# A change to a kernel

A Trainium2 kernel in raw Bass. Each change is traced through the code before it is run; then its result is given, and at the end why.

## The inputs

From the reference program:

~~~python
kernel_name = 'mk_seq_postln_d1_jaxref_r4_2d740a'
_drawn_inputs = setup_inputs
def setup_inputs(seed: int=0):
    np.random.seed(seed)
    _w = jnp.asarray
    def _L0_attn_setup():
        import jax, jax.numpy as jnp
        import numpy as np
        B, T, C = (2, 512, 512)
        NH, NKV, HD = (16, 8, 64)
        SOFTCAP = 50.0
        ROPE_BASE = 10000.0
        def _rotate_half(x):
            x1, x2 = (x[..., :x.shape[-1] // 2], x[..., x.shape[-1] // 2:])
            return jnp.concatenate((-x2, x1), axis=-1)
        def _rope_cos_sin(t, head_dim, dtype):
            inv_freq = 1.0 / ROPE_BASE ** (jnp.arange(0, head_dim, 2, dtype=jnp.int32).astype(jnp.float32) / head_dim)
            pos = jnp.arange(t, dtype=jnp.float32)
            freqs = pos[:, None] * inv_freq[None, :]
            emb = jnp.concatenate((freqs, freqs), axis=-1)
            return (jnp.cos(emb).astype(dtype)[None, None], jnp.sin(emb).astype(dtype)[None, None])
        key = jax.random.key(seed)
        ks = jax.random.split(key, 5)
        s = 0.02
        return {'X': jax.random.normal(ks[0], (B, T, C), dtype=jnp.float32), 'Wq': jax.random.normal(ks[1], (C, NH * HD), dtype=jnp.float32) * s, 'Wk': jax.random.normal(ks[2], (C, NKV * HD), dtype=jnp.float32) * s, 'Wv': jax.random.normal(ks[3], (C, NKV * HD), dtype=jnp.float32) * s, 'Wo': jax.random.normal(ks[4], (NH * HD, C), dtype=jnp.float32) * s}
    _L0_attn_in = _L0_attn_setup()
    def _L0_ffn_setup():
        import jax, jax.numpy as jnp
        import numpy as np
        EPS = 1e-07
        def per_token_quant_int8(x, eps=EPS):
            absmax = jnp.max(jnp.abs(x), axis=-1, keepdims=True)
            scale = jnp.maximum(absmax, eps) / 127.0
            q = jnp.clip(jnp.round(x / scale), -128, 127).astype(jnp.int8)
            return (q, scale)
        key = jax.random.key(seed)
        k1, k2, k3, k4 = jax.random.split(key, 4)
        B, S, IN, OUT = (4, 1024, 512, 512)
        x = jax.random.normal(k1, (B, S, IN), dtype=jnp.float32)
        weight = jax.random.randint(k2, (OUT, IN), -127, 128, dtype=jnp.int32).astype(jnp.int8)
        w_scale = jax.random.uniform(k3, (OUT, 1), dtype=jnp.float32) * 0.01 + 0.0001
        bias = jax.random.normal(k4, (OUT,), dtype=jnp.float32)
        return {'x': x, 'weight': weight, 'w_scale': w_scale, 'bias': bias}
    _L0_ffn_in = _L0_ffn_setup()
    _d = {'L0_attn_X': _L0_attn_in['X'], 'L0_attn_Wq': _L0_attn_in['Wq'], 'L0_attn_Wk': _L0_attn_in['Wk'], 'L0_attn_Wv': _L0_attn_in['Wv'], 'L0_attn_Wo': _L0_attn_in['Wo'], 'L0_ffn_weight': _L0_ffn_in['weight'], 'L0_ffn_w_scale': _L0_ffn_in['w_scale'], 'L0_ffn_bias': _L0_ffn_in['bias']}
    _x0 = _d['L0_attn_X']
    _d['L0_attn_X'] = jax.random.normal(jax.random.fold_in(jax.random.key(seed), 1), (4, 1024, 512), dtype=_x0.dtype)
    del _x0
    return _d
def setup_inputs(seed=0):
    import zlib
    import numpy as np
    out = dict(_drawn_inputs(seed))
    spreads = {}
    factors = {'L0_attn_Wq': 8.0, 'L0_attn_Wk': 8.0}
    for name, (base, spread) in spreads.items():
        noise = np.random.default_rng([zlib.crc32(name.encode()), seed]).standard_normal(out[name].shape)
        drawn = base * np.exp(spread * noise) if base else spread * noise
        out[name] = jnp.asarray(drawn.astype(out[name].dtype))
    for name, factor in factors.items():
        out[name] = (out[name] * factor).astype(out[name].dtype)
    return out
~~~

## The kernel

This version passes the check below. Parts that the changes do not touch are left out, as marked.

~~~python
from contextlib import ExitStack
import numpy as np
import concourse.bass as bass
from concourse import mybir
ALU = mybir.AluOpType
ACT = mybir.ActivationFunctionType
F32 = mybir.dt.float32
F32R = mybir.dt.float32r
BF16 = mybir.dt.bfloat16
F16 = mybir.dt.float16
I8 = mybir.dt.int8
I32 = mybir.dt.int32
AX_X = mybir.AxisListType.X
P = 128
NH, NKV, HD = 16, 8, 64
SOFTCAP = 50.0
SCORE_SCALE = 256.0 ** -0.5
ROPE_BASE = 10000.0
QUANT_EPS, LN_EPS = 1e-7, 1e-5
ROUND = 12582912.0
def attention_block(
    nc: bass.Bass,
# ... lines 23 to 34 left out
):
    B, T, C = X.shape
    NT = T // P
    KC = C // P
    REP = NH // NKV
    KO = NH * HD // P
    G = 4
    GQ = T // G
    HT = T // 2
    UB = 4
    U = UB * B
    XU = 4
    XW = T // XU
    ONE = HD
    VJ = HD + 1
    V_LO = NKV * VJ
    VW = V_LO + NKV * HD
    assert (T, C, REP, HD, KC, NT) == (1024, 512, 2, 64, 4, 8)
    def whole(c):
        return [[(c, kt)] for kt in range(2 * c + 1)]
    SCORE_BANKS = whole(0) + [[(0, 1), (1, 3)]] + whole(1) + whole(2) + [[(2, 5), (3, 7)]] + whole(3)
    NS = len(SCORE_BANKS) // 2
    NB = NKV * NS
    def strips(s):
        found = []
        for i in range(2):
            for n, (c, kt) in enumerate(SCORE_BANKS[2 * s + i]):
                late = kt == 2 * c + 1
                found.append((c, kt, i * 512 + n * GQ, c * GQ + late * P, P if late else GQ))
        return found
    def diagonals(s):
        found = []
        for i in range(2):
            for n, (c, kt) in enumerate(SCORE_BANKS[2 * s + i]):
                if kt == 2 * c:
                    found.append((i * 512, 2, GQ))
                elif kt == 2 * c + 1 and n == 0:
                    found.append((i * 512, 4, P))
        return found
    LAST_TILE = [max(s for s in range(NS) if any(f[0] == c for f in strips(s))) for c in range(G)]
    MASKS = [len(diagonals(s)) for s in range(NS)]
    LAG = 3
    PRING = LAG + 1
    HRING = LAG
    XRING = 2
    FRING = 3
    YRING = 3
    UW = 3 * 2 * KC * P
    w_scratch = nc.dram_tensor("w_scratch", [P, UB * UW], F32, kind="Internal").ap()
    wv_scratch = nc.dram_tensor("wv_scratch", [P, 2 * KC * C], F32, kind="Internal").ap()
    wo_scratch = nc.dram_tensor("wo_scratch", [P, 2 * KO * C], F32, kind="Internal").ap()
    y_scratch = nc.dram_tensor("y_scratch", [G, VJ, KO, REP * GQ], F32, kind="Internal").ap()
    r_scratch = nc.dram_tensor("r_scratch", [2, G, KO * REP * GQ], F32, kind="Internal").ap()
# ... lines 88 to 90 left out
    with ExitStack() as ctx:
        place = {}
        def sb(name, shape, dt=F32):
            place[name] = (nc.sbuf_base + 31) // 32 * 32
            return ctx.enter_context(nc.sbuf_tensor(name, shape, dt))
        def over(name, base, shape, dt, skip=0):
            return nc.alloc_sbuf_tensor_at(name, shape, dt, offset=place[base] + skip)
        def sem(name):
            return ctx.enter_context(nc.semaphore(name))
        KB = 1024
# ... lines 101 to 104 left out
        wo = over("wo", "qk", [P, 2, KO, C], F32R, skip=32 * KB)
# ... lines 106 to 134 left out
        x_in = sb("x_in", [P, XRING, C])
# ... lines 136 to 159 left out
        FFN_BLOCK = (2, 4, 5)
        q_big = blocks[:, 3, :]
        ps = ctx.enter_context(nc.psum_tensor("ps", [P, 8, 512], F32))
        SPREAD_BANK, PV_BANK, PROJ_BANK = 2, 4, 6
# ... lines 164 to 197 left out
        wo_lo_loaded = sem("wo_lo_loaded")
# ... lines 199 to 214 left out
        scored = sem("scored")
# ... lines 216 to 221 left out
        sums_kept = sem("sums_kept")
# ... lines 223 to 263 left out
        def rows_upto(b, t):
            return b * NT + t + 1
        def parts_upto(b, u):
            return b * XU + u + 1
        def chunks_upto(m, x):
            return 3 * m + x + 1
        def scores_upto(b, g):
            return b * NB + g + 1
        def groups_upto(b, j, c):
            return (b * NKV + j) * G + c + 1
        def masks_upto(b, g):
            j, s = divmod(g, NS)
            return (b * NKV + j) * sum(MASKS) + sum(MASKS[:s + 1])
        def stores_upto(b, t):
            s = t % FRING
            return 16 * (b * len(range(s, NT, FRING)) + t // FRING + 1)
        def k_puts_upto(m):
            return 32 * (m // 2 + 1)
        def q_puts_upto(m):
            return 64 * (m // 2 + 1)
        def divs_upto(b, c):
            return b * G + c + 1
        def bias_upto(b):
            return 16 * (min(b, B - 2) + 1)
        def unit_scored(m):
            return scores_upto(m // UB, (m % UB + 1) * 2 * NS - 1)
        def place_of(m, x):
            return (3 * m + x) % 2
        def wait_put(eng, m, x):
            for i in range(2):
                if x == 0:
                    eng.wait_ge(k_put[m % 2][i], k_puts_upto(m))
                else:
                    eng.wait_ge(q_put[m % 2][x - 1][i], q_puts_upto(m))
        def prob_place(g):
            return (g + 3) % PRING
        def hi_place(g):
            return (g + 2) % HRING
        def y_place(t):
            return (t + 1) % YRING
        def ring_upto(b, t, ring):
            return 16 * (b * len(range(t % ring, NT, ring)) + t // ring + 1)
        def between(m, x):
            return m == 0
        def chunk_bank(m, x):
            return (0, 2, PV_BANK)[x] if between(m, x) else PROJ_BANK
        def v_bank(b, t):
            return (PROJ_BANK + t % 2) if b == 0 or t < 2 or t >= NT - 2 else t % 2
        def rows_at(t):
            return 32 * (t % 2)
        def spread_bank(b, t):
            return PROJ_BANK if (b, t) == (B - 1, 0) else SPREAD_BANK
        def row_tile(t):
            return z[:, t % 2, :] if t % 4 >= 2 else blocks[:, t % 4, :]
        def ffn_tile(t):
            return last_tiles[:, t % 2, :] if t >= NT - 2 else blocks[:, FFN_BLOCK[t % FRING], :]
        def chunk_at(b, u, s, steps):
            m = UB * b + u + 1
            if s in steps and m < U and not between(m, steps.index(s)):
                return m, steps.index(s)
            return None
        def turns(b, u, *steps):
            return tuple(s + (2, 1, 1)[x] for x, s in enumerate(steps)) if u == UB - 1 else \
                tuple(s + 1 for s in steps) if b >= 1 and u == 0 else steps
        def at_end(b, u, s):
            return b >= 1 and u == 0 and s < 2
        def part_at(u, s):
            return {(2, 15): 0, (2, 16): 1, (2, 17): 2, (3, 0): 3}.get((u, s))
        def group_in(b, g):
            if g <= LAG:
                return None
            j, s = divmod(g - LAG - 1, NS)
            return (j, LAST_TILE.index(s)) if s in LAST_TILE else None
        def v_high(t):
            return v[:, t, 0:V_LO].rearrange("p (j e) -> p j e", e=VJ)[:, :, 0:HD]
        def raw_q_half(m, x):
            raw = raw_q1 if m else raw_q0
            return raw[:, :, :].rearrange("p k (h x d) -> p k h x d", x=2, d=HD // 2)[:, :, :, x, :]
        def raw_k_half(m, x):
            raw = raw_k1 if m else raw_k0
            return raw[:, :, :].rearrange("p k (h x d) -> p k h x d", x=2, d=HD // 2)[:, :, :, x, :]
        def k_half(w, x):
            return w_ring[:, 0, w, :, x * HD:(x + 1) * HD].rearrange("p k (h d) -> p k h d", h=2)
        def q_half(w, x):
            return w_ring[:, 1 + x, w, :, :].rearrange("p k (h d) -> p k h d", h=4)
        def put(eng, m, x):
            eng.wait_ge(rope_lo, chunks_upto(m, x))
            if m == 0:
                eng.wait_ge(wk_lo_done, 1)
                eng.wait_ge(wq_lo_done, 1)
            if m == 1:
                eng.wait_ge(wo_stored, 32)
            if m >= 2:
                eng.wait_ge(scored, unit_scored(m - 2))
            if m % UB == 1 and m > 1:
                eng.wait_ge(o_done, rows_upto(m // UB - 1, NT - 1))
            buf = qk[:, m % 2, :, :, :]
            parts = work_r[:, place_of(m, x), :, :].bitcast(F32)
            for i in range(2):
                if x == 0:
                    for half in range(2):
                        src = parts[64 * half + 32 * i:64 * half + 32 * (i + 1)].rearrange("p a t -> p (a t)")
                        eng.dma_start(buf[64 * half:64 * (half + 1), i, 2:4, :].rearrange("p a t -> p (a t)").bitcast(F32),
                                      src.unsqueeze(1).broadcast_to([32, 2, 2 * T])).then_inc(k_put[m % 2][i], 16)
                else:
                    cols = slice((x - 1) * HT, x * HT)
                    for r in range(REP):
                        h = REP * i + r
                        for half in range(2):
                            eng.dma_start(buf[64 * half:64 * (half + 1), i, r, cols].bitcast(F32),
                                          parts[32 * h:32 * (h + 1), :, half * HT:(half + 1) * HT]
                                          ).then_inc(q_put[m % 2][x - 1][i], 16)
        block = ctx.enter_context(nc.Block())
        @block.sync
        def _(sp):
            def load_x_turned(b, u):
                sp.dma_start(x_raw[:, :, u * XW:(u + 1) * XW], x_cols[b, u]).then_inc(xT_loaded[u], 16)
            def load_x(b, t):
                if t >= XRING:
                    sp.wait_ge(x1_done, rows_upto(b, t - XRING))
                sp.dma_start(x_in[:, t % XRING, :], x_rows[b, t]).then_inc(x_loaded[t % XRING], 16)
            def load_y(b, t):
                if t >= YRING:
                    sp.wait_ge(o_done, rows_upto(b, t - YRING))
                for h in range(REP):
                    n0 = h * GQ + t % 2 * P
                    sp.dma_start(y_raw[h * HD:(h + 1) * HD, y_place(t), :, :], y_scratch[t // 2, 0:HD, :, n0:n0 + P]
                                 ).then_inc(y_loaded[t % YRING], 16)
            def load_div(b, c):
                n = groups_upto(b, NKV - 1, c)
                sp.wait_ge(sums_put[0], 16 * ((n + 1) // 2))
                sp.wait_ge(sums_put[1], 16 * (n // 2))
                sp.dma_start(div[:, c, :], y_scratch[c, ONE].rearrange("j n -> (j n)").rearrange("(p n) -> p n", p=P)
                             ).then_inc(div_loaded[c], 16)
            def store_inverse(b, c):
                sp.wait_ge(inverse_lo, divs_upto(b, c))
                for part in range(2):
                    sp.dma_start(r_scratch[part, c].rearrange("(p n) -> p n", p=P),
                                 inverse[:, part, :].bitcast(F32)).then_inc(div_stored[c], 16)
            def load_rows(b, t):
                sp.wait_ge(div_stored[t // 2], 32 * (b + 1))
                if t >= 2:
                    sp.wait_ge(rows_spread, rows_upto(b, t - 2))
                for part in range(2):
                    r0 = rows_at(t) + REP * part
                    sp.dma_start(rows[r0:r0 + REP, :].rearrange("h (k n) -> h k n", k=KO).bitcast(F32),
                                 r_scratch[part, t // 2].rearrange("(k h t n) -> t h k n", k=KO, h=REP, t=2)[t % 2]
                                 ).then_inc(rows_loaded[t % 2], 16)
            def ask_wk(m):
                if m >= 1:
                    sp.wait_ge(wk_hi_done, m)
                if m >= 2:
                    sp.wait_ge(wq_lo_done, m)
                sp.dma_start((raw_k1 if m else raw_k0)[:, :, :],
                             Wk.rearrange("(k p) n -> p k n", p=P)[:, :, m * P:(m + 1) * P]).then_inc(wk_raw_in, 16)
            def ask_wq(m):
                if m >= 1:
                    sp.wait_ge(wk_lo_done, m + 1)
                    sp.wait_ge(wq_hi_done, m)
                sp.dma_start((raw_q1 if m else raw_q0)[:, :, :],
                             Wq.rearrange("(k p) n -> p k n", p=P)[:, :, 2 * m * P:2 * (m + 1) * P]
                             ).then_inc(wq_raw_in, 16)
            def keep_wk(m):
                sp.wait_ge(wk_lo_done, m + 1)
                sp.dma_start(w_scratch[:, m * UW:m * UW + UW // 3],
                             w_ring[:, 0, :, :, :].rearrange("p w k n -> p (w k n)").bitcast(F32)).then_inc(wk_kept, 16)
            def keep_wq(m):
                sp.wait_ge(wq_lo_done, m + 1)
                sp.dma_start(w_scratch[:, m * UW + UW // 3:(m + 1) * UW],
                             w_ring[:, 1:3, :, :, :].rearrange("p x w k n -> p (x w k n)").bitcast(F32)
                             ).then_inc(wq_kept, 16)
            def load_wk(m):
                u = m % UB
                if m < 2 * UB:
                    sp.wait_ge(wk_kept, 16 * UB)
                sp.dma_start(w_ring[:, 0, :, :, :].rearrange("p w k n -> p (w k n)").bitcast(F32),
                             w_scratch[:, u * UW:u * UW + UW // 3]).then_inc(wk_loaded, 16)
            def load_wq(m):
                u = m % UB
                if m < 2 * UB:
                    sp.wait_ge(wq_kept, 16 * UB)
                sp.dma_start(w_ring[:, 1:3, :, :, :].rearrange("p x w k n -> p (x w k n)").bitcast(F32),
                             w_scratch[:, u * UW + UW // 3:(u + 1) * UW]).then_inc(wq_loaded, 16)
            def load_wv(b, part):
                if b == 1:
                    sp.wait_ge(wv_stored, 16)
                    sp.wait_ge(wq_lo_done, UB)
                else:
                    sp.wait_ge(x2_done, rows_upto(b - 2, NT - 1))
                cols = slice(part * KC * C // 2, (part + 1) * KC * C // 2)
                sp.dma_start(w_v[:, :, :, :].rearrange("p w k n -> p (w k n)")[:, cols].bitcast(F32),
                             wv_scratch[:, cols]).then_inc(wv_loaded, 16)
            def put_sums(b, j, c):
                n = groups_upto(b, j, c)
                slot = (n - 1) % 2
                sp.wait_ge(sums_kept, n)
                if b >= 1 and (j, c) == (0, 0):
                    for s in range(YRING):
                        sp.wait_ge(y_loaded[s], 2 * ring_upto(b - 1, NT - 1 - (NT - 1 - s) % YRING, YRING))
                    for d in div_loaded:
                        sp.wait_ge(d, 16 * b)
                sp.dma_start(y_scratch[c, :, j, :], sums[0:VJ, slot, :]).then_inc(sums_put[slot], 16)
# ... lines 466 to 493 left out
            sp.wait_ge(wo_hi_done, 4)
            sp.dma_start(wo_scratch[:, 0:KO * C], wo[:, 0, :, :].rearrange("p k n -> p (k n)").bitcast(F32)
                         ).then_inc(wo_stored, 16)
            sp.wait_ge(wo_lo_done, 4)
            sp.dma_start(wo_scratch[:, KO * C:2 * KO * C], wo[:, 1, :, :].rearrange("p k n -> p (k n)").bitcast(F32)
                         ).then_inc(wo_stored, 16)
            for b in range(B):
                last = min(UB * b + UB, U - 1)
                for u in range(UB):
                    m = UB * b + u + 1
                    for s in range(2 * NS):
                        g = u * 2 * NS + s
                        if at := group_in(b, g):
                            put_sums(b, *at)
                        if b == 0 and s == 4 and u < UB - 1:
                            keep_wq(m)
# ... lines 510 to 519 left out
                            load_wv(b + 1, 0)
                            load_wv(b + 1, 3)
                        if u == UB - 1 and s == 14:
                            load_div(b, 0)
                        if at := chunk_at(b, u, s, turns(b, u, 6, 11, 15)):
                            put(sp, *at)
                        if s == turns(b, u, 0, 0, 12)[2] and m < U:
                            sp.wait_ge(projected, chunks_upto(m, 2))
                            if u == 2 and b + 1 < B:
                                load_x_turned(b + 1, 0)
                                load_x_turned(b + 1, 1)
                            elif m % UB == 0:
                                load_wv(b + 1, 1)
                                load_wv(b + 1, 2)
                            elif UB <= m + 1 < U:
                                load_wq(m + 1)
                        if u == 2 and b + 1 < B and s == 13:
                            load_x_turned(b + 1, 2)
                            load_x_turned(b + 1, 3)
                        if u == 2 and b + 1 < B and s == 15:
                            load_wq(m + 1)
                        if u == UB - 1 and s == 11:
                            sp.wait_ge(scored, scores_upto(b, u * 2 * NS + NS - 1))
                            sp.dma_start(wo[:, 0, :, :].rearrange("p k n -> p (k n)").bitcast(F32),
                                         wo_scratch[:, 0:KO * C]).then_inc(wo_hi_loaded, 16)
                        if u == UB - 1 and s == 15:
                            wait_put(sp, last, 1 if b + 1 < B else 2)
                            load_y(b, 0)
                            load_y(b, 1)
                        if (b, u, s) == (B - 1, UB - 1, 16):
                            store_inverse(b, 0)
                        if u == UB - 1 and s == 17:
                            load_div(b, 1)
                if b + 1 < B:
                    store_inverse(b, 0)
                wait_put(sp, last, 2)
                load_rows(b, 0)
                load_rows(b, 1)
                store_inverse(b, 1)
                sp.wait_ge(scored, scores_upto(b, NB - 1))
                sp.dma_start(wo[:, 1, :, :].rearrange("p k n -> p (k n)").bitcast(F32),
                             wo_scratch[:, KO * C:2 * KO * C]).then_inc(wo_lo_loaded, 16)
                put_sums(b, NKV - 1, G - 2)
                if b + 1 < B:
                    load_div(b, 2)
                    put_sums(b, NKV - 1, G - 1)
                    load_div(b, 3)
                    load_y(b, 2)
                    for t in range(XRING):
                        load_x(b, t)
                    load_rows(b, 2)
                    load_rows(b, 3)
                else:
                    load_y(b, 2)
                    load_div(b, 2)
                    load_x(b, 0)
                    load_rows(b, 2)
                    put_sums(b, NKV - 1, G - 1)
                    load_rows(b, 3)
                    load_div(b, 3)
                    load_x(b, 1)
                for t in range(NT):
                    if t < 2:
                        store_inverse(b, t + 2)
                    if t + YRING < NT:
                        load_y(b, t + YRING)
                    if t + XRING < NT:
                        load_x(b, t + XRING)
                    if t + 4 < NT:
                        load_rows(b, t + 4)
                    if t == 1 and b + 1 < B:
                        sp.wait_ge(v_summed, rows_upto(b + 1, NT - 1))
                        sp.dma_start(w_scale[:, :], ffn_w_scale.rearrange("n a -> (a n)").partition_broadcast(P)
                                     ).then_inc(w_scale_loaded, 16)
                        sp.dma_start(bias[:, :], ffn_bias.partition_broadcast(P)).then_inc(bias_loaded, 16)
                        load_wk(UB * b + UB + 1)
                        load_wq(UB * b + UB + 1)
        @block.tensor
        def _(pe):
            def project(m, x, lo, hi):
                b = m // UB
                bank = chunk_bank(m, x)
                if lo == 0:
                    pe.wait_ge(xT_lo, parts_upto(b, XU - 1 if x == 2 else XU // 2 - 1))
                    if x == 0:
                        if m == 1:
                            pe.wait_ge(v_lo_done, rows_upto(0, NT - 1))
                        if m < UB:
                            pe.wait_ge(wk_lo_done, m + 1)
                        else:
                            pe.wait_ge(wk_loaded, 16 * (m - UB + 1))
                    elif m < UB:
                        pe.wait_ge(wq_lo_done, m + 1)
                    else:
                        pe.wait_ge(wq_loaded, 16 * (m - UB + 1))
                    if m > 0:
                        pe.wait_ge(proj_read, chunks_upto(m, x) - 1)
                        if m % UB == 1 and m > 1:
                            pe.wait_ge(x1_done, rows_upto(b - 1, NT - 1))
                    elif x == 1:
                        pe.wait_ge(tables_kept, 2)
                products = [(n, k, w, a) for n in range(2) for k in range(KC) for w, a in ((0, 0), (0, 1), (1, 0))]
                for at, (n, k, w, a) in list(enumerate(products))[lo:hi]:
                    if x == 0 and at == len(products) // 2:
                        pe.wait_ge(xT_lo, parts_upto(b, XU - 1))
                    half, slot = (n, 0) if x == 0 else (x - 1, 1 + n)
                    mm = nc.tensor.matmul(ps[:, bank + n, :], w_ring[:, slot, w, k, :],
                                          xT[:, a, k, half * HT:(half + 1) * HT],
                                          start=(k == w == a == 0), stop=(k == KC - 1 and w == 1))
                if hi == len(products):
                    mm.then_inc(projected, 1)
            def project_v(b, t):
                pe.wait_ge(xT_lo, parts_upto(b, t * P // XW))
                if b >= 1:
# ... lines 634 to 636 left out
                    if t == 2:
                        pe.wait_ge(capped, scores_upto(b - 1, NB - 2))
                if t >= (2 if b == 0 else 4):
                    pe.wait_ge(v_lo_done, rows_upto(b, t - 2))
# ... lines 641 to 649 left out
            def turn_tables():
                pe.wait_ge(const_made, 3)
                pe.wait_ge(tables_spread, 1)
                for n, bank in enumerate((PV_BANK, 2)):
                    for t in range(NT):
                        mm = nc.tensor.transpose(ps[:, bank + t // 4, t % 4 * P:(t % 4 + 1) * P],
                                                 tables[:, n, t, :, :].rearrange("p r d -> p (r d)"), ident[:, :])
                    mm.then_inc(tables_turned, 1)
            def score(b, g):
                j, s = divmod(g, NS)
                n, i = UB * b + j // 2, j % 2
                if s == 0:
                    pe.wait_ge(k_put[n % 2][i], k_puts_upto(n))
                    pe.wait_ge(q_put[n % 2][0][i], q_puts_upto(n))
                if s == 2:
                    pe.wait_ge(q_put[n % 2][1][i], q_puts_upto(n))
                if g < 2 and b == 0:
                    pe.wait_ge(proj_read, chunks_upto(0, g))
                elif g == 0:
                    pe.wait_ge(v_lo_done, rows_upto(b, NT - 3))
                elif g == 1:
                    pe.wait_ge(y_scaled, rows_upto(b - 1, NT - 1))
                else:
                    pe.wait_ge(capped, scores_upto(b, g - 2))
                for c, kt, col, q0, w in strips(s):
                    keys = slice(kt * P, (kt + 1) * P)
                    for part in (0, 1):
                        mm = nc.tensor.matmul(
                            scores[:, g % 2, col:col + REP * w].rearrange("p (h q) -> p h q", h=REP),
                            qk[:, n % 2, i, 3 - part, keys], qk[:, n % 2, i, 0:REP, q0:q0 + w],
                            start=(part == 0), stop=(part == 1))
                mm.then_inc(scored, 1)
            def weigh(b, g):
                j, s = divmod(g, NS)
                pe.wait_ge(low_done, scores_upto(b, g))
                if g == 0:
                    pe.wait_ge(v_lo_done, rows_upto(b, NT - 1))
                    pe.wait_ge(ones_set, 1)
                for c, kt, col, q0, w in strips(s):
                    first = (c, kt) == ((c, 0) if c % 2 == 0 else (c, 2 * c + 1))
                    if first and (j, c) == (0, 0) and b >= 1:
                        pe.wait_ge(qT_ready, rows_upto(b - 1, NT - 1))
                    if first and (j, c) == (0, 1) and b >= 1:
                        pe.wait_ge(scaled, rows_upto(b - 1, NT - 1))
                    if first and (j, c) < (0, 2) and b == 0:
                        pe.wait_ge(proj_read, chunks_upto(0, 2))
                    if first and (j, c) >= (0, 2):
                        pe.wait_ge(sums_kept, groups_upto(b, j, c) - 2)
                    for low, width, p in ((0, VJ, prob_hi), (0, VJ, prob_lo), (1, HD, prob_hi)):
                        v0 = V_LO + HD * j if low else VJ * j
                        sums_ps = ps[0:width, PV_BANK + c % 2, :].rearrange("p (h q) -> p h q", h=REP)
                        at = hi_place(g) if p is prob_hi else prob_place(g)
                        mm = nc.tensor.matmul(
                            sums_ps[:, :, GQ - w:GQ], v[:, kt, v0:v0 + width],
                            p[:, at, col:col + REP * w].rearrange("p (h q) -> p h q", h=REP),
                            start=(first and not low and p is prob_hi), stop=True, skip_group_check=True)
                mm.then_inc(pv_done, 1)
            def spread_rows(b, t):
                if t == 0:
# ... lines 709 to 711 left out
                    else:
                        pe.wait_ge(capped, scores_upto(b, NB - 1))
                else:
                    pe.wait_ge(y_scaled, rows_upto(b, t - 1))
                    if t == 1:
                        pe.wait_ge(capped, scores_upto(b, NB - 1))
                pe.wait_ge(rows_loaded[t % 2], 32 * (b * NT // 2 + t // 2 + 1))
                for e in range(2):
# ... lines 720 to 722 left out
            def project_out(b, t, lo, hi):
                bank = ps[:, PROJ_BANK + t % 2, :]
                products = [(k, a, w) for k in range(KO) for a, w in ((0, 0), (0, 1), (1, 0))]
                products.sort(key=lambda p: p[1] if t else (p[2], p[1]))
                if lo == (2 * KO if t else KO):
                    pe.wait_ge(y_lo_done, rows_upto(b, t))
                if lo == 0:
# ... lines 730 to 736 left out
                    else:
                        pe.wait_ge(proj_read, chunks_upto(U - 1, 2))
                if t == 0 and lo == 2 * KO:
                    pe.wait_ge(wo_lo_loaded, b * 16 + 16)
                for n, (k, a, w) in list(enumerate(products))[lo:hi]:
                    mm = nc.tensor.matmul(bank, (y_lo[:, y_place(t), k, :] if a else y_hi[t % 2][:, k, :]),
                                          wo[:, w, k, :], start=(n == 0), stop=(n == 3 * KO - 1))
                if hi == 3 * KO:
                    mm.then_inc(o_done, 1)
            def turn_q(b, t):
                pe.wait_ge(q_done, rows_upto(b, t))
                if t == 0:
                    pe.wait_ge(sums_kept, groups_upto(b, NKV - 1, G - 1))
                for k in range(KC):
                    mm = nc.tensor.transpose(q16_ps[:, k * P:(k + 1) * P], q16[:, k * P:(k + 1) * P], ident16[:, :])
                mm.then_inc(q_turned, 1)
            def linear(b, t):
                pe.wait_ge(qT_ready, rows_upto(b, t))
                if t == 0:
                    pe.wait_ge(ffn_cast, 1)
                if t >= 1:
                    pe.wait_ge(scaled, rows_upto(b, t - 1))
                for k in range(KC):
                    mm = nc.tensor.matmul(ffn_ps, q16T[:, k, :], ffn_wT[:, k, :], start=(k == 0), stop=(k == KC - 1))
                mm.then_inc(acc_done, 1)
            for t in range(4):
                project_v(0, t)
                if t == 2:
                    turn_tables()
            project(0, 0, 0, 24)
            project(0, 1, 0, 24)
            project_v(0, 4)
            project(0, 2, 0, 24)
            for t in range(5, NT):
                project_v(0, t)
            for b in range(B):
                more = b + 1 < B
                for u in range(UB):
                    for s in range(2 * NS):
                        g = u * 2 * NS + s
                        if not at_end(b, u, s):
                            score(b, g)
                        for part in range(3):
                            at = chunk_at(b, u, s - part, turns(b, u, 0, 5, 9))
                            if at and not (b >= 1 and u == 0 and at[1] == 0):
                                project(*at, 8 * part, 8 * part + 8)
                        if g >= LAG:
                            weigh(b, g - LAG)
                weigh(b, NB - 3)
                if more:
                    project_v(b + 1, 0)
                weigh(b, NB - 2)
                if not more:
                    spread_rows(b, 0)
                weigh(b, NB - 1)
                if more:
                    project_v(b + 1, 1)
                    project_v(b + 1, 2)
                    project_v(b + 1, 3)
                    spread_rows(b, 0)
                    project_v(b + 1, 4)
                    project_v(b + 1, 5)
                spread_rows(b, 1)
                if more:
                    project_v(b + 1, 6)
                    project_v(b + 1, 7)
                    score(b + 1, 0)
                for t in range(NT):
                    if 1 <= t < NT - 1:
                        spread_rows(b, t + 1)
                    for third in range(3):
                        project_out(b, t, third * KO, (third + 1) * KO)
                    if t >= 2:
                        linear(b, t - 2)
                    if t >= 1:
                        turn_q(b, t - 1)
                m = UB * b + UB + 1
                if more:
                    score(b + 1, 1)
                    project(m, 0, 0, 8)
                linear(b, NT - 2)
                if more:
                    project(m, 0, 8, 20)
                turn_q(b, NT - 1)
                if more:
                    project(m, 0, 20, 24)
                linear(b, NT - 1)
        @block.scalar
        def _(act):
            def split_x(b, u):
                act.wait_ge(xT_loaded[u], b * 16 + 16)
                cols = slice(u * XW, (u + 1) * XW)
                nc.scalar.activation(xT[:, 0, :, cols], x_raw[:, :, cols], ACT.Copy).then_inc(xT_hi, 1)
            def split_wk(m):
                act.wait_ge(wk_raw_in, 16 * (m + 1))
                if m:
                    act.wait_ge(projected, chunks_upto(m - 1, 0))
                    act.wait_ge(wk_kept, 16 * m)
                nc.scalar.activation(k_half(0, 0), raw_k_half(m, 0), ACT.Copy)
                nc.scalar.activation(k_half(0, 1), raw_k_half(m, 1), ACT.Copy).then_inc(wk_hi_done, 1)
            def split_wq(m):
                act.wait_ge(wq_raw_in, 16 * (m + 1))
                if m:
                    act.wait_ge(projected, chunks_upto(m - 1, 2))
                    act.wait_ge(wq_kept, 16 * m)
                nc.scalar.activation(q_half(0, 0), raw_q_half(m, 0), ACT.Copy)
                nc.scalar.activation(q_half(0, 1), raw_q_half(m, 1), ACT.Copy).then_inc(wq_hi_done, 1)
            def split_wo(n):
                if n == 0:
                    act.wait_ge(wo_raw_in, 16)
                rows = slice(2 * n, 2 * n + 2)
                nc.scalar.activation(wo[:, 0, rows, :], wo_raw[:, rows, :], ACT.Copy).then_inc(wo_hi_done, 1)
            def round_v(b, t):
                act.wait_ge(v_summed, rows_upto(b, t))
                if b >= 1 and t == 0:
                    act.wait_ge(pv_done, scores_upto(b - 1, NB - 1))
                nc.scalar.activation(v_high(t), ps[:, v_bank(b, t), :].rearrange("p (j d) -> p j d", j=NKV),
                                     ACT.Copy).then_inc(v_hi_done, 1)
            def keep_tables():
                for n, (table, bank) in enumerate(((cosT, PV_BANK), (sinT, 2))):
                    act.wait_ge(tables_turned, n + 1)
                    nc.scalar.activation(table[:, :], ps[:, bank:bank + 2, :].rearrange("p a c -> p (a c)"),
                                         ACT.Copy).then_inc(tables_kept, 1)
            def round_rope(m, x):
                act.wait_ge(rotated, chunks_upto(m, x))
                place = place_of(m, x)
                nc.scalar.activation(work_r[:, place, 1, :], work[:, place, 0, :], ACT.Copy).then_inc(rope_hi, 1)
            def cap(b, g):
                act.wait_ge(scored, scores_upto(b, g))
                if b == 0 and g == 0:
                    act.wait_ge(wv_stored, 16)
# ... lines 868 to 874 left out
                if g >= PRING:
                    act.wait_ge(pv_done, scores_upto(b, g - PRING))
                nc.scalar.activation(probs[:, prob_place(g), :], scores[:, g % 2, :], ACT.Tanh,
                                     scale=SCORE_SCALE / SOFTCAP).then_inc(capped, 1)
            def exponent(b, g):
                act.wait_ge(capped, scores_upto(b, g))
                nc.scalar.activation(probs[:, prob_place(g), :], probs[:, prob_place(g), :], ACT.Exp,
                                     scale=SOFTCAP).then_inc(exped, 1)
            def round_first(b):
                act.wait_ge(masked, masks_upto(b, 0))
                act.wait_ge(o_done, rows_upto(b - 1, NT - 1))
                act.wait_ge(rounded, scores_upto(b - 1, NB - 1))
                nc.scalar.activation(prob_hi[:, hi_place(0), :], probs[:, prob_place(0), :], ACT.Copy).then_inc(rounded, 1)
            def keep_sums(b, j, c):
                n = groups_upto(b, j, c)
                slot = (n - 1) % 2
                act.wait_ge(pv_done, scores_upto(b, j * NS + LAST_TILE[c]))
                if n > 2:
                    act.wait_ge(sums_put[slot], 16 * ((n - 1) // 2))
                elif n == 1:
                    act.wait_ge(ffn_cast, 1)
                    act.wait_ge(tables_spread, 1)
                if b >= 1 and j == 0 and c < 2:
                    act.wait_ge(x1_done, rows_upto(b - 1, NT - 1))
                nc.scalar.activation(sums[0:VJ, slot, :], ps[0:VJ, PV_BANK + c % 2, :], ACT.Copy).then_inc(sums_kept, 1)
            def round_y(b, t):
                act.wait_ge(y_scaled, rows_upto(b, t))
                if t >= 2:
                    act.wait_ge(o_done, rows_upto(b, t - 2))
                else:
                    act.wait_ge(pv_done, scores_upto(b, NB - 4 + t))
                nc.scalar.activation(y_hi[t % 2][:, :, :], y_raw[:, y_place(t), :, :], ACT.Copy).then_inc(y_hi_done, 1)
            def norm1(b, t):
                act.wait_ge(shift1, rows_upto(b, t))
                nc.scalar.activation(row_tile(t), row_tile(t), ACT.Identity, bias=shift[:, 0:1],
                                     scale=rstd[:, 0:1]).then_inc(z_done, 1)
# ... lines 911 to 920 left out
            def norm2(b, t):
                act.wait_ge(shift2, rows_upto(b, t))
                nc.scalar.activation(ffn_tile(t), ffn_tile(t), ACT.Identity,
                                     bias=shift[:, 1:2], scale=rstd[:, 1:2]).then_inc(normed, 1)
            def store(b, t):
                act.wait_ge(normed, rows_upto(b, t))
                act.dma_start(out_rows[b, t], ffn_tile(t)).then_inc(out_stored[t % FRING], 16)
            def keep_q(b, t):
                act.wait_ge(q_turned, rows_upto(b, t))
                nc.scalar.activation(q16T[:, :, :].rearrange("p k n -> p (k n)"), q16_ps, ACT.Copy).then_inc(qT_ready, 1)
# ... lines 931 to 952 left out
            split_wo(3)
            round_v(0, 5)
            round_rope(0, 2)
            round_v(0, 6)
            round_v(0, 7)
            for b in range(B):
                more = b + 1 < B
                for u in range(UB):
                    for s in range(2 * NS):
                        g = u * 2 * NS + s
                        if at := group_in(b, g):
                            keep_sums(b, *at)
                        if at := chunk_at(b, u, s, turns(b, u, 5, 10, 14)):
                            round_rope(*at)
                        if b >= 1 and u == 0 and s < 4:
                            continue
                        cap(b, g)
                        if more and (part := part_at(u, s)) is not None:
                            split_x(b + 1, part)
                        exponent(b, g)
                        if b >= 1 and g == 5:
                            norm2(b - 1, NT - 1)
                            store(b - 1, NT - 1)
                        if b == 0 and s == 1 and u < UB - 1:
                            split_wq(u + 1)
                        if b == 0 and s == 8 and u < UB - 2:
                            split_wk(u + 2)
                keep_sums(b, NKV - 1, G - 2)
                if more:
                    keep_sums(b, NKV - 1, G - 1)
                    for t in range(4):
                        round_v(b + 1, t)
                round_y(b, 0)
                if not more:
                    keep_sums(b, NKV - 1, G - 1)
                if more:
                    round_v(b + 1, 4)
                    round_v(b + 1, 5)
                round_y(b, 1)
                if more:
                    round_v(b + 1, 6)
                    round_v(b + 1, 7)
                for t in range(1, NT):
                    if t >= 2:
                        keep_q(b, t - 2)
                    if t >= 4:
                        norm2(b, t - 4)
                    norm1(b, t - 1)
                    if t >= 4:
                        store(b, t - 4)
                    if t + 1 < NT:
                        round_y(b, t + 1)
                    if more and t == NT - 1:
                        cap(b + 1, 0)
                    quantise(b, t - 1)
                if more:
                    exponent(b + 1, 0)
                keep_q(b, NT - 2)
                norm2(b, NT - 4)
                norm1(b, NT - 1)
                store(b, NT - 4)
                if more:
                    round_first(b + 1)
                quantise(b, NT - 1)
                if more:
                    cap(b + 1, 1)
                    norm2(b, NT - 3)
# ... lines 1020 to 1035 left out
        def _(dve):
            def split_x(b, u):
                dve.wait_ge(xT_hi, parts_upto(b, u))
                cols = slice(u * XW, (u + 1) * XW)
                nc.vector.tensor_tensor(xT[:, 1, :, cols], x_raw[:, :, cols],
                                        xT[:, 0, :, cols].bitcast(F32), ALU.subtract).then_inc(xT_lo, 1)
            def split_v(b, t):
                dve.wait_ge(v_hi_done, rows_upto(b, t))
                nc.vector.tensor_tensor(v[:, t, V_LO:VW].rearrange("p (j d) -> p j d", j=NKV),
                                        ps[:, v_bank(b, t), :].rearrange("p (j d) -> p j d", j=NKV),
                                        v_high(t).bitcast(F32), ALU.subtract).then_inc(v_lo_done, 1)
            def rope_read(m, x):
                if x == 0:
                    turn_keys(m, 0)
                    turn_keys(m, 1)
                else:
                    turn_queries(m, x)
# ... lines 1053 to 1064 left out
            def rope_work(m, x):
                return [work[:, place_of(m, x), n, :].rearrange("p (a c) -> p a c", a=2) for n in range(2)]
# ... lines 1067 to 1093 left out
            def rope_low(m, x):
                dve.wait_ge(rope_hi, chunks_upto(m, x))
                place = place_of(m, x)
                nc.vector.tensor_tensor(work_r[:, place, 0, :], work[:, place, 0, :],
                                        work_r[:, place, 1, :].bitcast(F32), ALU.subtract).then_inc(rope_lo, 1)
            def round_probs(b, g):
                if MASKS[g % NS]:
                    dve.wait_ge(masked, masks_upto(b, g))
                else:
                    dve.wait_ge(exped, scores_upto(b, g))
                if g >= HRING:
                    dve.wait_ge(pv_done, scores_upto(b, g - HRING))
                elif b >= 1:
                    dve.wait_ge((o_done, acc_done, x2_done)[g], rows_upto(b - 1, NT - 1))
                    if g == 1:
                        dve.wait_ge(rounded, scores_upto(b, 0))
                        dve.wait_ge(x2_done, rows_upto(b - 1, NT - 2))
                nc.vector.tensor_copy(prob_hi[:, hi_place(g), :], probs[:, prob_place(g), :]).then_inc(rounded, 1)
            def low_probs(b, g):
                dve.wait_ge(rounded, scores_upto(b, g))
                nc.vector.tensor_tensor(prob_lo[:, prob_place(g), :], probs[:, prob_place(g), :],
                                        prob_hi[:, hi_place(g), :].bitcast(F32), ALU.subtract).then_inc(low_done, 1)
            def probs_of(b, g):
                round_probs(b, g)
                low_probs(b, g)
# ... lines 1119 to 1129 left out
            def scale_y(b, t):
                dve.wait_ge(rows_spread, rows_upto(b, t))
                dve.wait_ge(y_loaded[t % YRING], 2 * ring_upto(b, t, YRING))
                row = y_raw[:, y_place(t), :, :].rearrange("p k n -> p (k n)")
                nc.vector.tensor_tensor(row, ps[:, spread_bank(b, t):spread_bank(b, t) + 2, :].rearrange("p a c -> p (a c)"), row,
                                        ALU.mult).then_inc(y_scaled, 1)
# ... lines 1136 to 1149 left out
            def shift_by(b, t, n, rstd_done, done):
                dve.wait_ge(rstd_done, rows_upto(b, t))
                nc.vector.tensor_scalar(shift[:, n:n + 1], mv[:, n, 0:1], rstd[:, n:n + 1], -1.0, ALU.mult,
                                        ALU.mult).then_inc(done, 1)
# ... lines 1154 to 1177 left out
            def stats2(b, t):
                dve.wait_ge(x2_done, rows_upto(b, t))
                if t >= 1:
                    dve.wait_ge(shift2, rows_upto(b, t - 1))
                nc.vector.bn_stats(stats[:, 1, :], ffn_tile(t)).then_inc(stat2, 1)
                dve.wait_ge(stat2, rows_upto(b, t))
                dve.sem_inc(wait_passed, 1)
                nc.vector.bn_aggr(mv[:, 1, :], stats[:, 1, :]).then_inc(mv2, 1)
            def residual2(b, t):
                dve.wait_ge(scaled, rows_upto(b, t))
                dve.wait_ge(bias_loaded, bias_upto(b))
                dve.wait_ge(x2_done, rows_upto(b, t - 1))
                nc.vector.tensor_tensor(f16[:, :], ffn_tile(t), bias[:, :], ALU.add).then_inc(biased, 1)
                dve.wait_ge(biased, rows_upto(b, t))
                nc.vector.tensor_tensor(ffn_tile(t), f16[:, :], row_tile(t), ALU.add).then_inc(x2_done, 1)
# ... lines 1193 to 1296 left out
        def _(pool):
            def split_wk(m):
                pool.wait_ge(wk_hi_done, m + 1)
                nc.gpsimd.tensor_tensor(k_half(1, 0), raw_k_half(m, 0), k_half(0, 0).bitcast(F32), ALU.subtract)
                nc.gpsimd.tensor_tensor(k_half(1, 1), raw_k_half(m, 1), k_half(0, 1).bitcast(F32), ALU.subtract
                                        ).then_inc(wk_lo_done, 1)
            def split_wq(m):
                pool.wait_ge(wq_hi_done, m + 1)
                nc.gpsimd.tensor_tensor(q_half(1, 0), raw_q_half(m, 0), q_half(0, 0).bitcast(F32), ALU.subtract)
                nc.gpsimd.tensor_tensor(q_half(1, 1), raw_q_half(m, 1), q_half(0, 1).bitcast(F32), ALU.subtract
                                        ).then_inc(wq_lo_done, 1)
            def split_wo(n):
                pool.wait_ge(wo_hi_done, n + 1)
                rows = slice(2 * n, 2 * n + 2)
                nc.gpsimd.tensor_tensor(wo[:, 1, rows, :], wo_raw[:, rows, :], wo[:, 0, rows, :].bitcast(F32),
                                        ALU.subtract).then_inc(wo_lo_done, 1)
            def mask(b, g):
                if not MASKS[g % NS]:
                    return
                pool.wait_ge(exped, scores_upto(b, g))
                pool.sem_inc(wait_passed, 1)
                for col, n, step in diagonals(g % NS):
# ... lines 1319 to 1324 left out
            def split_y(b, t):
                pool.wait_ge(y_hi_done, rows_upto(b, t))
                nc.gpsimd.tensor_tensor(y_lo[:, y_place(t), :, :], y_raw[:, y_place(t), :, :],
                                        y_hi[t % 2][:, :, :].bitcast(F32), ALU.subtract).then_inc(y_lo_done, 1)
            def inverse_std(b, t, n, mv_done, eps_done, done, used):
                pool.wait_ge(mv_done, rows_upto(b, t))
                if t >= 1:
                    pool.wait_ge(used, rows_upto(b, t - 1))
                nc.gpsimd.tensor_tensor(veps[:, n:n + 1], mv[:, n, 1:2], eps[:, :], ALU.add).then_inc(eps_done, 1)
                pool.wait_ge(eps_done, rows_upto(b, t))
                nc.gpsimd.tensor_tensor(rstd[:, n:n + 1], veps[:, n:n + 1], minus_half[:, :],
                                        ALU.pow).then_inc(done, 1)
            def residual2(b, t):
                pool.wait_ge(scaled, rows_upto(b, t))
                if t == 0:
                    pool.wait_ge(bias_loaded, bias_upto(b))
                if t >= 1:
                    pool.wait_ge(x2_done, rows_upto(b, t - 1))
                nc.gpsimd.tensor_tensor(f16[:, :], ffn_tile(t), bias[:, :], ALU.add).then_inc(biased, 1)
                pool.wait_ge(biased, rows_upto(b, t))
                nc.gpsimd.tensor_tensor(ffn_tile(t), f16[:, :], row_tile(t), ALU.add).then_inc(x2_done, 1)
# ... lines 1346 to 1408 left out
_INS = ["L0_attn_X", "L0_attn_Wq", "L0_attn_Wk", "L0_attn_Wv", "L0_attn_Wo", "L0_ffn_weight",
        "L0_ffn_w_scale", "L0_ffn_bias"]
def rope_tables(T):
    inv_freq = (1.0 / np.float32(ROPE_BASE) ** (np.arange(0, HD, 2, dtype=np.float32) / np.float32(HD))
                ).astype(np.float32)
    angle = (np.arange(T, dtype=np.float32)[:, None] * inv_freq[None, :]).astype(np.float32)
    sine = np.sin(angle).astype(np.float32)
    return np.cos(angle).astype(np.float32), sine
def kernel(**inputs):
# ... lines 1418 to 1422 left out
    X = arrays.pop("L0_attn_X")
    arrays = {"X": X, "X_T": np.ascontiguousarray(X.transpose(0, 2, 1)), **arrays}
    B, T, C = X.shape
    arrays["rope_cos"], arrays["rope_sin"] = rope_tables(T)
    args = [nc.dram_tensor(name, a.shape, mybir.dt.from_np(a.dtype), kind="ExternalInput").ap()
            for name, a in arrays.items()]
    result = nc.dram_tensor("result", (B, T, C), F32, kind="ExternalOutput").ap()
# ... lines 1430 to 1433 left out
~~~

## The check

Each version is built for the chip and then run in the instruction-level simulator with its race detector on. The run must end, and the outputs must be finite and agree with the reference within bounds. A version can fail by a data race, a semaphore race, a deadlock, NaN or inf, wrong values, a read of memory that it has not written, or a refusal by the build. The simulator fills memory that was never written with NaN and refuses most reads of bytes that still belong to an earlier tile.

## Change 1, to the kernel above

~~~diff
--- before.py
+++ after.py
@@ -373,6 +373,9 @@
                             eng.dma_start(buf[64 * half:64 * (half + 1), i, r, cols].bitcast(F32),
                                           parts[32 * h:32 * (h + 1), :, half * HT:(half + 1) * HT]
                                           ).then_inc(q_put[m % 2][x - 1][i], 16)
+        def load_wo_lo(eng):
+            eng.dma_start(wo[:, 1, :, :].rearrange("p k n -> p (k n)").bitcast(F32),
+                          wo_scratch[:, KO * C:2 * KO * C]).then_inc(wo_lo_loaded, 16)
         block = ctx.enter_context(nc.Block())
         @block.sync
         def _(sp):
@@ -544,21 +547,25 @@
                                          wo_scratch[:, 0:KO * C]).then_inc(wo_hi_loaded, 16)
                         if u == UB - 1 and s == 15:
                             wait_put(sp, last, 1 if b + 1 < B else 2)
+                            if b + 1 == B:
+                                store_inverse(b, 0)
                             load_y(b, 0)
+                            if b + 1 < B:
+                                load_y(b, 1)
+                        if (b, u, s) == (B - 1, UB - 1, 16):
+                            load_rows(b, 0)
                             load_y(b, 1)
-                        if (b, u, s) == (B - 1, UB - 1, 16):
-                            store_inverse(b, 0)
                         if u == UB - 1 and s == 17:
                             load_div(b, 1)
                 if b + 1 < B:
                     store_inverse(b, 0)
-                wait_put(sp, last, 2)
-                load_rows(b, 0)
+                    wait_put(sp, last, 2)
+                    load_rows(b, 0)
                 load_rows(b, 1)
                 store_inverse(b, 1)
-                sp.wait_ge(scored, scores_upto(b, NB - 1))
-                sp.dma_start(wo[:, 1, :, :].rearrange("p k n -> p (k n)").bitcast(F32),
-                             wo_scratch[:, KO * C:2 * KO * C]).then_inc(wo_lo_loaded, 16)
+                if b + 1 < B:
+                    sp.wait_ge(scored, scores_upto(b, NB - 1))
+                    load_wo_lo(sp)
                 put_sums(b, NKV - 1, G - 2)
                 if b + 1 < B:
                     load_div(b, 2)
@@ -571,13 +578,13 @@
                     load_rows(b, 3)
                 else:
                     load_y(b, 2)
-                    load_div(b, 2)
                     load_x(b, 0)
                     load_rows(b, 2)
+                    load_div(b, 2)
                     put_sums(b, NKV - 1, G - 1)
+                    load_x(b, 1)
                     load_rows(b, 3)
                     load_div(b, 3)
-                    load_x(b, 1)
                 for t in range(NT):
                     if t < 2:
                         store_inverse(b, t + 2)
@@ -977,6 +984,9 @@
                             split_wq(u + 1)
                         if b == 0 and s == 8 and u < UB - 2:
                             split_wk(u + 2)
+                if not more:
+                    act.wait_ge(scored, scores_upto(b, NB - 1))
+                    load_wo_lo(act)
                 keep_sums(b, NKV - 1, G - 2)
                 if more:
                     keep_sums(b, NKV - 1, G - 1)
~~~

### Trace

1. The diff, hunk by hunk.
 - Helper `load_wo_lo(eng)`: DMA from `wo_scratch` into `wo[:, 1]`, adding 16 to `wo_lo_loaded`.
 - SP, last batch, u=3, s=15: `store_inverse(b, 0)` moves before `load_y(b, 0)`. At s=16, `load_rows(b, 0)` comes before `load_y(b, 1)`.
 - SP after the loop: `wait_put(sp, last, 2)`, `load_rows(b, 0)`, the `scored` wait and the low-`wo` load are kept only for b < B-1.
 - SP tail, last batch: `load_x(b, 0)` now precedes `load_div(b, 2)`, and `load_x(b, 1)` now precedes `load_rows(b, 3)` and `load_div(b, 3)`.
 - ACT, last batch: waits on `scored`, then issues `load_wo_lo(act)` before `keep_sums(b, NKV - 1, G - 2)`.

2. Constants. There are 18 score banks, so NS=9 and NB=72; B=4 and U=16. The tiles end at LAST_TILE=[0,2,5,8]. With LAG=3, group (7,0) falls at g=67 (u=3, s=13), and (7,1) at g=69 (s=15). Groups (7,2) and (7,3) come after the loop. For b=3 the group counts n are 125, 126, 127 and 128, and `slot = (n - 1) % 2` gives 0, 1, 0, 1.

3. Can SP hang at s=15 on `inverse_lo`? `load_div(3, 0)` is issued at s=14. The passing order already needed `inverse_lo` before `load_div(b, 1)` at s=17, so only the two `load_y` calls have moved behind this wait. Their reader is `scale_y`, which first waits `rows_spread`. That needs `rows_loaded`, then `div_stored[0]`, then this same inverse, so inverse 0 cannot wait for `y_loaded` of this batch. No cycle arises here. The body of invert is left out.

4. Does the removed `wait_put(sp, last, 2)` matter? last=min(16,15)=15. In the last batch the s=15 line waits with x=2, before both `load_y` and the moved `load_rows(3, 0)`. Its value is still held by SP. `load_rows(3, 0)` waits `div_stored[0] >= 128`, which is met by the two DMAs just issued. It writes rows 0..3, while `load_rows(3, 1)` writes rows 32..35. The rows' earlier readers belong to batch 2, before this batch's inverse.

5. Source of `load_y(3, 1)`: t//2=0, so y_scratch[0]. `load_div(3, 0)` waited `sums_put[0] >= 1008` and `sums_put[1] >= 992`, covering n=125. For `load_y(3, 2)`, c=1, and `load_div(3, 1)` at s=17 waited both at 1008, covering n=126.

6. Low `wo` on the ACT queue. `qk` takes 64 KiB and `wo` starts at 32 KiB, so `wo[:, 1]` is 48..64 KiB, which is buffer 1, i=1. Its last reader is score(3, 71), with n=15 and i=1. ACT waits `scored >= 288` first. PE had waited `k_put` and both `q_put` values for that buffer, which orders the writes too. `wo_scratch` is complete because `put` for m=1 waits `wo_stored >= 32`, and PE's scores lie downstream. An ACT-issued DMA is HWDGE and copies F32 to F32, so no cast is asked for.

7. Do increments of `wo_lo_loaded` from SP and ACT mix? Batches 0 to 2 bring 48 from SP. PE waited 48 in `project_out(2, 0)`, and `put` for m=13 waits `o_done` of batch 2 before the keys ACT later sees scored. The ACT increment takes 48 to 64 for PE's wait of 64, with no other increment in flight.

8. The reordered tail. Printed order for b=3 is now: `put_sums(7, 2)`, `load_y(b, 2)`, `load_x(b, 0)`, `load_rows(b, 2)`, `load_div(b, 2)`, `put_sums(7, 3)`, `load_x(b, 1)`, `load_rows(b, 3)`, `load_div(b, 3)`. Both `load_x` calls have t < XRING, so neither waits. Which waits used to stand before them?
 - Before `load_x(3, 0)`: `load_div(3, 2)` with n=127, waiting `sums_put[0] >= 1024` and `sums_put[1] >= 1008`. The first says that `put_sums(7, 2)`, slot 0, has finished.
 - Before `load_x(3, 1)`: `load_div(3, 3)` with n=128, waiting `sums_put[1] >= 1024`, so `put_sums(7, 3)`, slot 1, has finished.

9. Does `x_in` share bytes with `sums`? The declaration of `sums` is left out, so the waits have to answer. `keep_sums` writes only `sums` and reads PV banks, yet for b >= 1, j=0, c < 2 it waits `x1_done` of the previous batch's last row. `x1_done` is precisely what `load_x` uses to free an `x_in` slot. The PSUM read needs only `pv_done`. So the wait guards the first write of each `sums` slot against residual1's last reads. The shapes match as well: `x_in` is [128, 2, 512], and `sums[0:VJ, slot, :]` takes 512 columns for each of two slots. In the other batches both `load_x` calls follow `load_div(b, 3)`. This strongly indicates that `sums` overlays `x_in`, slot on slot, although the placement line itself is not printed.

10. Running it with that overlay. SP waits `sums_kept >= 127` and issues the DMA reading `sums` slot 0, partitions 0..64. Then `load_y(3, 2)` is issued without a wait, and `load_x(3, 0)` starts writing slot 0 on all partitions. Both DMAs are on the SP queue. The Trainium skill's DMA page says a later DMA is not ordered behind an earlier one across the 16 engines, and that only a completion semaphore orders them. `load_rows(b, 2)` and `load_div(b, 2)` come afterwards and cannot help.

11. The same for slot 1: `put_sums(7, 3)` reads slot 1, and `load_x(3, 1)` follows immediately with no wait. The former guard, `load_div(3, 3)`, is now two calls later. For n=128, `sums_kept` says that ACT's copy into the slot ended, not that the DMA out of it did.

12. Could the delayed `load_div(3, 2)` deadlock with `load_rows(3, 2)`? The latter waits `rows_spread` of row 0, issued by PE after weigh(70) and needing `rows_loaded[0]`, requested at s=16. Nothing printed on that path needs `div_loaded[2]`. Part of spread_rows and the DVE's main order are left out.

13. Weighing. The ACT load, the earlier inverse store and the earlier row load each keep their ordering. The two `load_x` moves drop the `sums_put` waits that stood between a DMA reading a `sums` slot and a DMA writing the matching `x_in` slot. If the overlay inferred in step 9 holds, the detector should report an unordered read and write, first on slot 0 in the last batch. The remaining uncertainty is the unseen placement of `sums`. The forecast is a data race.

Verdict before the run: it fails with a data race (chance of passing: 21 in 100).

### Result

The version failed with a data race.

~~~text
RaceCondition: Single-core race (core 0)
WRITE(x_in) without proper synchronization with prior op READ(sums_74) that updates sums_put0 to 1024, but this WRITE only waited on sums_put0 >= 1008. Both are SDMA packets (numbered per (queue, engine) ring, over the whole run, in the order their producers registered them): prior is packets on HWDGE queue of SP (qSPDynamicHW) engines 0,1,2,3,4,5,6,7,8,9,10,11,12 (#709 on engine 0); current is packets on HWDGE queue of SP (qSPDynamicHW) engines 0,1,2,3,4,5,6,7,8,9,10,11,12,13,14,15 (#712 on engine 0): the two DMAs spray these bytes over their engines differently (or the simulator does not kno [cut]
Prior Instruction I-1265 :  SP DMACopy wait:S[sums_kept]>=127 out=[dt.float32@y_scratch_set+536064:[[4096, 65], [1, 512]]] in=[dt.float32@sums_74_set:[[1024, 65], [1, 512]]] queue=qSPDynamicHW mode=Copy oob_is_err=True cce_op=AluOpType.bypass single_packet=False ant_dge_precooked=True  update:S[sums_put0]+=16
Current Instruction I-1268 :  SP DMACopy out=[dt.float32@x_in_set:[[1024, 128], [1, 512]]] in=[dt.float32@X_set+1572864:[[512, 128], [1, 512]]] queue=qSPDynamicHW mode=Copy oob_is_err=True cce_op=AluOpType.bypass single_packet=False ant_dge_precooked=True  update:S[x_loaded0]+=16
~~~

## Trying a fix

Step 10 found it: I-1265 is `put_sums(3, 7, 2)`, raising `sums_put0` to 1024; I-1268 is `load_x(3, 0)`, holding only 1008. Step 11 gives slot 1's twin. Each moved `load_x` needs its slot's full count; explicit waits supply it and keep the new order. The message is cut.

~~~diff
--- before.py
+++ after.py
@@ -579,8 +579,10 @@
                 else:
                     load_y(b, 2)
+                    sp.wait_ge(sums_put[0], 16 * (groups_upto(b, NKV - 1, G - 1) // 2))
                     load_x(b, 0)
                     load_rows(b, 2)
                     load_div(b, 2)
                     put_sums(b, NKV - 1, G - 1)
+                    sp.wait_ge(sums_put[1], 16 * (groups_upto(b, NKV - 1, G - 1) // 2))
                     load_x(b, 1)
                     load_rows(b, 3)
~~~

Both waits ask for 16 * (128 // 2) = 1024, the count each slot reaches with its own last `put_sums`, issued just before on SP. Neither can hang on a later increment, and each orders the read before the write. The delayed `load_div(b, 2)`, the earlier `load_rows(b, 0)` and the low-`wo` load on ACT remain; a second fault there, in left-out DVE or PE lines or overlays, is the main risk, and looks unlikely. Chance of passing: 85 in 100.

The patched version passed the check.

The run bears out that the wait on `sums_put[0]` for 1024 closes the reported slot 0 race; it did not test the slot 1 wait alone, and nothing was run on a chip. The patch cures the fault and restores the order that slot 0 needs; the slot 1 wait rests on the placement of `sums`, which is not printed. It gives up issuing each `load_x` while its slot's `put_sums` is in flight, and SP issues the `load_rows` that follows only after that wait. The alternative is `load_x` after the matching `load_div`, whose own waits give that order.

## Why change 1 failed

The deciding rule is on the Trainium skill's DMA page: nothing but the completion semaphore orders DMAs across the 16 engines. Within one ring, that is one queue of one engine, a later packet's write does come after an earlier packet's read, but that does not cover this pair: the message lists engines 0 to 12 for the 65-partition read and 0 to 15 for the 128-partition write, so the same bytes can lie on different rings. Before the change, `load_div(b, 2)` stood before `load_x(b, 0)` and `load_div(b, 3)` before `load_x(b, 1)`, and their waits on `sums_put` separated read from overwrite. A chip could therefore store rows of X in place of attention sums (not run).

The trace in hindsight. Steps 8 to 10 decided it: the waits that had stood before each `load_x` were listed, the overlay was inferred from the `x1_done` wait in `keep_sums`, and the pair was then followed. Step 9 rested on the unprinted placement of `sums`, and the message settles that for slot 0. The slot 1 pair of step 11 is a likely second instance. The message does not name it, and the patched version guards it with a wait of its own. Steps 3 and 12 leaned partly on left-out bodies. The patched version keeps the moved `wo` load, the earlier inverse store and the earlier row load, and passes with them, so the check found no fault there.

To carry over. When DMA issues are reordered on one queue, list the semaphore waits inside each call that moved, and check whether a later DMA that overwrites shared bytes relied on one of them for an earlier DMA's read. Sharing the queue is enough for that pair only where the read and the write of the same bytes run on the same engine's ring.
